# A change to a kernel

A Trainium2 kernel in raw Bass. Each change is traced through the code before it is run; then its result is given, and at the end why.

## The inputs

The reference program's inputs, by name, type and shape:

~~~text
x: float32 [32, 32, 128]
ctx_1024: float32 [32, 257, 128]
L0_xattn_wq: float32 [128, 128]
L0_xattn_bq: float32 [128]
L0_xattn_wk: float32 [128, 128]
L0_xattn_bk: float32 [128]
L0_xattn_wv: float32 [128, 128]
L0_xattn_bv: float32 [128]
L0_xattn_wo: float32 [128, 128]
L0_xattn_bo: float32 [128]
L0_attn_WA: float32 [128, 128]
L0_attn_WB: float32 [128, 128]
L0_attn_WAf: float32 [128, 128]
L0_attn_WBf: float32 [128, 128]
L0_attn_w1: float32 [1, 128]
L0_attn_w2: float32 [1, 128]
L0_attn_b: float32 [1]
L0_attn_Wc: float32 [1, 128]
L0_ffn_gate_kernel: float32 [128, 8]
L0_ffn_w0: float32 [8, 128, 512]
L0_ffn_w1: float32 [8, 128, 512]
L0_ffn_wo: float32 [8, 512, 128]
~~~

## The kernel

This version passes the check below. Parts that the changes do not touch are left out, as marked.

~~~python
from contextlib import ExitStack
import concourse.bass as bass
from concourse import mybir
F32 = mybir.dt.float32
F32R = mybir.dt.float32r
BF16 = mybir.dt.bfloat16
F16 = mybir.dt.float16
I32 = mybir.dt.int32
U32 = mybir.dt.uint32
ALU = mybir.AluOpType
ACT = mybir.ActivationFunctionType
AX = mybir.AxisListType
B, SQ, D = 32, 32, 128
SKV = 257
KEYS = 256
H, HD = 16, 8
G, J = 4, 4
TOK = B * SQ
NT = TOK // 128
BPT = 128 // SQ
E, F, FC = 8, 512, 4
TOPK = 2
WALK = 5
PARTS = ((0, 3), (3, NT))
PART_TILES = tuple(hi - lo for lo, hi in PARTS)
PART_ROWS = tuple(TOPK * 128 * n for n in PART_TILES)
PART_SLOTS = tuple((rows + E * 127) // 128 for rows in PART_ROWS)
PART_FROM = (0, PART_SLOTS[0])
MOST_TILES, MOST_SLOTS = max(PART_TILES), max(PART_SLOTS)
SLOT_TILES = sum(PART_SLOTS)
# ... lines 31 to 45 left out
HEAD_GROUPS = ((0, 1), (1, 4), (4, 6), (6, 8))
LATE_TILES = (4, 8)
def build(nc, x, ctx_keys, ctx_last, weights, mix, mix_back, vectors, rows, gate, w01, wo, out):
    with ExitStack() as stack:
        def sb(name, shape, dt=F32):
            return stack.enter_context(nc.sbuf_tensor(name, shape, dt))
        def sem(name):
            return stack.enter_context(nc.semaphore(name))
# ... lines 54 to 70 left out
        plan = sb("plan", [128, E + MOST_TILES * E])
# ... lines 72 to 83 left out
        norm_ft = sb("norm_ft", [128, TOK])
# ... lines 85 to 98 left out
        neg_max = [sb(f"neg_max{n}", [128, G]) for n in range(2)]
# ... lines 100 to 115 left out
        pick = sb("pick", [128, TOPK, NT, E])
        chosen = sb("chosen", [128, NT, E], BF16)
        before = sb("before", [128, 128], BF16)
# ... lines 119 to 122 left out
        square = sb("square", [128, E, E])
        n_tiles = sb("n_tiles", [128, E])
        first_tile = sb("first_tile", [128, E])
        end_tile = sb("end_tile", [128, E])
        slot = sb("slot", [128, MOST_TILES, E])
# ... lines 128 to 130 left out
        slot_in_tile = sb("slot_in_tile", [128, TOPK, MOST_TILES], U32)
        row_back = sb("row_back", [128, TOPK, NT])
        slot_nos = sb("slot_nos", [128, 128], F16)
        in_tile = sb("in_tile", [128, TOPK, MOST_TILES, MOST_SLOTS])
        row_in_tile = sb("row_in_tile", [128, TOPK, MOST_TILES, MOST_SLOTS], F16)
        at_slot = sb("at_slot", [128, TOPK * MOST_TILES, 128], F16)
# ... lines 137 to 152 left out
        planes_sb = [pt_sb[c][:].rearrange("p t (n d) -> p (t n) d", d=D) for c in range(TOPK)]
        token_no = sb("token_no", [128, LATE_HI - LATE_LO, 128])
        late_token = [sb(f"late_token{n}", [128, 1]) for n in range(LATE)]
        late_at = [sb(f"late_at{n}", [128, LATE_HI - LATE_LO, 128]) for n in range(LATE)]
        out_sb = norm_tok
# ... lines 158 to 164 stand in the diff
        o_bank = bank[7]
        x_in = [sem(f"x_in{n}") for n in range(2)]
        w_in, vec_in, row_in, gate_in, last_in = (
            sem(n) for n in ("w_in", "vec_in", "row_in", "gate_in", "last_in"))
        ctx_in = [sem(f"ctx_in{n}") for n in range(CTX_BUFS)]
        mix_in, expert_in = sem("mix_in"), sem("expert_in")
        table_stored = [sem(f"table_stored{g}") for g in range(2)]
        w01_in = [sem(f"w01_in{n}") for n in range(W01_BUFS)]
        slot_in = [sem(f"slot_in{n}") for n in range(SLOT_BUFS)]
        y_stored = [sem(f"y_stored{n}") for n in range(Y_BUFS)]
        plane_in = [sem(f"plane_in{n}") for n in range(3)]
        planes_added, sum_ready, out_done = sem("planes_added"), sem("sum_ready"), sem("out_done")
        kv_done, kv_ready, kv_bias_ready, k_last_ready, qbd_ready = (
            sem(n) for n in ("kv_done", "kv_ready", "kv_bias_ready", "k_last_ready", "qbd_ready"))
        scores_done, max_ready, probs_ready, pt_done, pt0_ready, pt1_ready = (
            sem(n) for n in ("scores_done", "max_ready", "probs_ready", "pt_done", "pt0_ready", "pt1_ready"))
        last_kept, pv_done, o_masked_ready, o_half_ready, o_added = (
            sem(n) for n in ("last_kept", "pv_done", "o_masked_ready", "o_half_ready", "o_added"))
        masks_ready, scales_ready, scale_rows_ready, spread_done, spread_read, att_ready = (
            sem(n) for n in ("masks_ready", "scales_ready", "scale_rows_ready", "spread_done", "spread_read", "att_ready"))
        slot_turned, slot_ft_ready, gate_half_done, up_half_done, silu_ready, hid_ready = (
            sem(n) for n in ("slot_turned", "slot_ft_ready", "gate_half_done", "up_half_done",
                             "silu_ready", "hid_ready"))
        meta_kept = sem("meta_kept")
        token_no_ready, zero_ready, planes_cleared, late_at_ready, late_spread = (
            sem(n) for n in ("token_no_ready", "zero_ready", "planes_cleared", "late_at_ready", "late_spread"))
        y_done, y_ready = sem("y_done"), sem("y_ready")
        pool_step, dve_step = sem("pool_step"), sem("dve_step")
        consts_ready, xbo_ready, blocks_ready, mix_ready = (
            sem(n) for n in ("consts_ready", "xbo_ready", "blocks_ready", "mix_ready"))
        ctx_first_in = sem("ctx_first_in")
        head_var, head_shift, late_normed, head_turned, head_ft_ready, head_q_done, head_q_ready = (
            sem(n) for n in ("head_var", "head_shift", "late_normed", "head_turned", "head_ft_ready", "head_q_done", "head_q_ready"))
        head_normed = [sem(f"head_normed{n}") for n in range(2)]
        late_ft_ready, late_q_ready, first_q_ready = sem("late_ft_ready"), sem("late_q_ready"), sem("first_q_ready")
        kl_done, kl_ready = sem("kl_done"), sem("kl_ready")
        var1_ready, norm1_ready, sum_kept, z_ready, edge_ready, gate_log_ready, gate_ready = (
# ... lines 202 to 208 stand in the diff
            sem(n) for n in ("empty_ready", "twin_ready", "row_w_ready", "tile_expert_ready"))
        in_tile_ready, row_in_tile_ready, at_slot_ready, slot_row_done, slot_row_ready = (
            sem(n) for n in ("in_tile_ready", "row_in_tile_ready", "at_slot_ready", "slot_row_done", "slot_row_ready"))
        residual_in_bank, first_out_ready = sem("residual_in_bank"), sem("first_out_ready")
        block = stack.enter_context(nc.Block())
        def tile(t):
            return slice(t * 128, (t + 1) * 128)
        def walks(b):
# ... lines 217 to 226 stand in the diff
        def edge_tile(i):
            return edge_ft[:, BPT * (i % 4):BPT * (i % 4 + 1), :]
        def turn_bank(s):
            return bank[4] if s < PART_SLOTS[0] else bank[7]
        def part_of(s):
            return 0 if s < PART_SLOTS[0] else 1
# ... lines 233 to 247 left out
        def _(sp):
# ... lines 249 to 272 left out
            def store_rows(g):
                lo, hi = PARTS[g]
                sp.wait_ge(twin_ready, (PARTS[0][1], WALK + 1)[g])
                sp.wait_ge(row_w_ready, TOPK * (g + 1))
# ... lines 277 to 281 left out
            def load_w01(s):
                if s in PART_FROM:
                    sp.wait_ge(tile_expert_ready, PART_FROM.index(s) + 1)
                expert = sp.value_load(tile_expert[0:1, s:s + 1], min_val=0, max_val=E - 1)
                if s >= W01_BUFS:
                    sp.wait_ge(up_half_done, s - W01_BUFS + 1)
                sp.dma_start(w01_now[s % W01_BUFS][:], w01[bass.ds(expert, 1), :, :, :].rearrange("e p m f -> p (e m) f")
                             ).then_inc(w01_in[s % W01_BUFS], 16)
            def first_results():
                for s in range(PART_SLOTS[0] - Y_BUFS, PART_SLOTS[0]):
                    sp.wait_ge(y_stored[s % Y_BUFS], y_stores(s))
                lo, hi = PARTS[0]
                for c in range(TOPK):
                    sp.dma_start(planes_sb[c][:, lo:hi, :], plane_view(0, c)).then_inc(plane_in[0], 16)
            def store_first():
                lo, hi = PARTS[0]
                sp.wait_ge(first_out_ready, 1)
                sp.dma_start(out[128 * lo:128 * hi, :].rearrange("(t p) d -> p t d", p=128), out_sb[:, lo:hi, :]
# ... lines 300 to 312 stand in the diff
            for n in range(2):
                lo, hi = ends[n]
                for c in range(TOPK):
                    sp.dma_start(planes_sb[c][:, lo:hi, :], plane_view(1, c)[:, lo - LATE_LO:hi - LATE_LO, :]
# ... lines 317 to 324 left out
        def _(pool):
            steps = [0]
            def own(ins):
                steps[0] += 1
                ins.then_inc(pool_step, 1)
                pool.wait_ge(pool_step, steps[0])
            def head_inverse_roots(n):
# ... lines 332 to 335 left out
                else:
                    own(pool.tensor_tensor(rstd[:, t], var_eps[:, t], minus_half[:, t], ALU.pow))
                    pool.tensor_tensor(shift[:, t], minus_mean[:, t], rstd[:, t], ALU.mult).then_inc(head_shift, 1)
            def late_normalise(i):
                pool.tensor_scalar(norm_tok[:, i, :], x_tok[:, i, :], mean_var[:, i, 0:1], rstd[:, i:i + 1],
                                   ALU.subtract, ALU.mult).then_inc(late_normed, 1)
# ... lines 342 to 352 left out
            def expert_constants():
# ... lines 354 to 382 left out
                pool.affine_select(out=expert_before[:], in_=expert_before[:], compare_op=ALU.is_gt, fill=0.0,
                                   base=0, pattern=[[1, E], [-1, E]], channel_multiplier=0).then_inc(consts_ready, 1)
            def mix_constants():
# ... lines 386 to 394 left out
                pool.tensor_scalar(half_b[:], vec_sb[:, V_B], 0.5, None, ALU.mult).then_inc(mix_ready, 1)
            def normalise1(i):
                pool.wait_ge(var1_ready, i + 1)
                own(pool.tensor_tensor(rstd[:, i:i + 1], var_eps[:, i:i + 1], minus_half[:, i:i + 1], ALU.pow))
                pool.tensor_scalar(norm_tok[:, i, :], x1_tok[:, i, :], mean_var[:, i, 0:1], rstd[:, i:i + 1],
                                   ALU.subtract, ALU.mult).then_inc(norm1_ready, 1)
            def keep_sum(i):
                pool.wait_ge(norm1_ready, i + 1)
                pool.tensor_tensor(u_x1[:, i, :], norm_tok[:, i, :], x1_tok[:, i, :], ALU.add).then_inc(sum_kept, 1)
            def normalise2(i):
                pool.wait_ge(x2_var_ready, i + 1)
                own(pool.tensor_tensor(rstd[:, i:i + 1], var_eps[:, i:i + 1], minus_half[:, i:i + 1], ALU.pow))
                pool.tensor_scalar(rows_tok[:, i, 0, 0:D], x2_tok[:, i, :], mean_var[:, i, 0:1], rstd[:, i:i + 1],
                                   ALU.subtract, ALU.mult).then_inc(x3_ready, 1)
# ... lines 409 to 411 left out
            def row_weights(g):
                lo, hi = PARTS[g]
                pool.wait_ge(top_tanh_ready, g + 1)
                for c in range(TOPK):
                    pool.tensor_scalar(rows_tok[:, lo:hi, c, D], top_tanh[:, lo:hi], 0.5 - c, 0.5, ALU.mult, ALU.add
                                       ).then_inc(row_w_ready, 1)
            def rows_in_tiles(g):
                (lo, hi), n, slots = PARTS[g], PART_TILES[g], PART_SLOTS[g]
                pool.wait_ge(in_tile_ready, g + 1)
# ... lines 421 to 426 stand in the diff
                    pool.wait_ge(slot_row_ready, PART_FROM.index(s) + 1)
                if s >= SLOT_BUFS:
                    pool.wait_ge(slot_turned, s - SLOT_BUFS + 1)
                    pool.wait_ge(meta_kept, s - SLOT_BUFS + 1)
                pool.indirect_dma_start(slot_sb[s % SLOT_BUFS][:], None, table[part_of(s)],
                                        bass.IndirectOffsetOnAxis(slot_row[:, s:s + 1], 0)
                                        ).then_inc(slot_in[s % SLOT_BUFS], 16)
            def residual(i):
                pool.wait_ge(row_in, 16)
                pool.wait_ge(x_in[min(i, 1)], 16)
                pool.tensor_tensor(x1_tok[:, i, :], x_tok[:, i, :], row_sb[:, 0, :], ALU.add).then_inc(xbo_ready, 1)
            def last_key(b):
                if b >= KV_BUFS:
                    pool.wait_ge(scores_done, G * (b - KV_BUFS + 1))
                pool.tensor_copy(kv_sb[b % KV_BUFS][:, 0, KEYS:SKV], k_last[:, b:b + 1]).then_inc(k_last_ready, 1)
            def queries(i):
                if i >= 2:
                    pool.wait_ge(scores_done, G * BPT * (i - 1))
# ... lines 445 to 448 left out
                shape = [128, BPT, J, SQ]
# ... lines 450 to 453 left out
            def keep_last(b):
                pool.wait_ge(probs_ready, G * (b + 1))
                pool.tensor_copy(sum_last[:, 1, b, :], p_sb[b % 2][:, :, KEYS]).then_inc(last_kept, 1)
            def add_heads(b):
                pool.wait_ge(o_masked_ready, b + 1)
                m, h = o_masked[b % 2], o_half[b % 2]
                pool.tensor_tensor(h[:], m[:, 0:2, :], m[:, 2:4, :], ALU.add).then_inc(o_half_ready, 1)
                pool.wait_ge(o_half_ready, b + 1)
                pool.tensor_tensor(o_ft[:, SQ * b:SQ * (b + 1)], h[:, 0, :], h[:, 1, :], ALU.add).then_inc(o_added, 1)
            def spread_scales(i):
# ... lines 464 to 466 left out
                shape = [128, 2 * BPT * G, SQ]
                pool.tensor_tensor(scale_rows[:].rearrange("p s k g q -> p (s k g) q"),
                                   scales[:].rearrange("p s n -> p (s n)").unsqueeze(2).to_broadcast(shape),
                                   query_ident[:].unsqueeze(1).to_broadcast(shape), ALU.mult).then_inc(scale_rows_ready, 1)
# ... lines 471 to 475 left out
            for b in range(B + 2):
                if b + 2 < B:
                    last_key(b + 2)
                if 1 <= b <= B:
                    keep_last(b - 1)
# ... lines 481 to 487 stand in the diff
                    spread_scales(b // BPT - 1)
                if b in (0, 3):
                    head_inverse_roots(2 + b // 3)
# ... lines 491 to 496 left out
                for i in range(WALK):
# ... lines 498 to 501 left out
                    if b == BPT * i + 14:
                        normalise2(i)
                    if b == BPT * i + 15:
# ... lines 505 to 515 stand in the diff
                pool.wait_ge(y_ready, s + 1)
                if s == PART_FROM[1]:
                    pool.wait_ge(planes_cleared, 16 * TOPK)
                pool.indirect_dma_start(
                    planes[part_of(s)], bass.IndirectOffsetOnAxis(y_row[s % Y_BUFS][:], 0), y_sb[s % Y_BUFS][:], None,
                    bounds_check=last_row[part_of(s)], oob_is_err=False).then_inc(y_stored[s % Y_BUFS], 16)
            def end_part(s):
                if s == 0:
                    pool.wait_ge(var1_ready, WALK + 1)
                    pool.tensor_tensor(rstd[:, late], var_eps[:, late], minus_half[:, late], ALU.pow).then_inc(rstd_ready, 1)
                elif s == 2:
                    pool.wait_ge(norm1_ready, WALK + 1)
                    pool.tensor_tensor(u_x1[:, late, :], norm_tok[:, late, :], x1_tok[:, late, :], ALU.add
                                       ).then_inc(sum_kept, 1)
                elif s == 5:
                    pool.wait_ge(x2_var_ready, WALK + 1)
# ... lines 532 to 540 stand in the diff
            for s in range(SLOT_TILES):
                if 1 <= s <= STORED:
# ... lines 543 to 554 stand in the diff
                    own(pool.tensor_tensor(planes_sb[1][:, lo:hi, :], planes_sb[0][:, lo:hi, :], planes_sb[1][:, lo:hi, :],
                                           ALU.add))
                    pool.tensor_tensor(out_sb[:, lo:hi, :], planes_sb[1][:, lo:hi, :], x2_tok[:, lo:hi, :], ALU.add
                                       ).then_inc(first_out_ready, 1)
            for n, t in enumerate((slice(LATE_LO, LATE_MID), slice(LATE_MID, LATE_HI))):
                pool.wait_ge(plane_in[1 + n], 16 * TOPK)
                pool.tensor_tensor(planes_sb[1][:, t, :], planes_sb[0][:, t, :], planes_sb[1][:, t, :], ALU.add
                                   ).then_inc(planes_added, 1)
        @block.scalar
        def _(act):
# ... lines 565 to 575 left out
            def head_features(n, src):
                act.wait_ge(head_turned, n + 1)
                t = slice(128 * HEAD_GROUPS[n][0], 128 * HEAD_GROUPS[n][1])
                act.activation(norm_ft[:, t], src, ACT.Copy).then_inc(head_ft_ready, 1)
# ... lines 580 to 584 left out
            act.activation(v_last[:], s_bank[0][:, B:2 * B], ACT.Copy).then_inc(kl_ready, 1)
            def softmax(b):
# ... lines 587 to 589 left out
                for g in range(G):
                    act.wait_ge(max_ready, G * b + g + 1)
# ... lines 592 to 609 left out
            for b in range(B + 1):
# ... lines 611 to 616 left out
                for i in range(WALK):
                    if b == BPT * i + 12:
                        act.wait_ge(o_masked_ready, b - 1)
                        act.wait_ge(mix_ready, 1)
                        act.activation(z_tile(i, 0).rearrange("p (k q) -> p k q", q=SQ)[:, :, 1:SQ],
                                       o_bank[:, 384:512].rearrange("p (k q) -> p k q", q=SQ)[:, :, 1:SQ],
# ... lines 623 to 629 stand in the diff
                    top_weights(0)
            def slot_features(s):
                act.wait_ge(slot_turned, s + 1)
                if s >= 2:
                    act.wait_ge(up_half_done, s - 1)
                act.activation(slot_ft[s % 2][:], turn_bank(s)[:, 0:128], ACT.Copy).then_inc(slot_ft_ready, 1)
            def end_part(s):
                if s == 2:
                    act.wait_ge(turned1, 1)
                    act.wait_ge(edge_ready, WALK + 1)
                    act.activation(z_ft[:, 128 * (WALK - 4):128 * (NT - 4)].rearrange("p (k q) -> p k q", q=SQ)[:, :, 1:SQ],
                                   bank[7][:, 0:128 * (NT - WALK)].rearrange("p (k q) -> p k q", q=SQ)[:, :, 1:SQ],
# ... lines 642 to 652 stand in the diff
            for s in range(SLOT_TILES):
                if s + 1 < SLOT_TILES:
                    slot_features(s + 1)
                act.wait_ge(gate_half_done, s + 1)
                if s >= 2:
                    act.wait_ge(hid_ready, s - 1)
                act.activation(silu_sb[s % 2][:], bank[s % 2][:], ACT.Silu).then_inc(silu_ready, 1)
                end_part(s)
        @block.tensor
        def _(pe):
# ... lines 663 to 665 left out
            def head_turn(n, dst):
                pe.wait_ge(head_normed[n], 1)
                first = HEAD_GROUPS[n][0]
# ... lines 669 to 671 left out
            def head_queries(n, dst):
                pe.wait_ge(head_ft_ready, n + 1)
                t = slice(128 * HEAD_GROUPS[n][0], 128 * HEAD_GROUPS[n][1])
                pe.matmul(dst, w_sb[:, W_Q], norm_ft[:, t], start=True, stop=True).then_inc(head_q_done, 1)
# ... lines 676 to 689 left out
            def scores(b):
# ... lines 691 to 696 left out
                for g in range(G):
                    if b >= 1:
                        pe.wait_ge(probs_ready, G * (b - 1) + g + 1)
                    rows = slice(SQ * g, SQ * (g + 1))
                    pe.matmul(s_bank[g][:, 0:SKV], qbd_sb[b // BPT % 2][rows, b % BPT, :, :].rearrange("p j q -> p (j q)"),
                              kv_sb[b % KV_BUFS][rows, 0, :], start=True, stop=True).then_inc(scores_done, 1)
            def turn_probs(b):
                pe.wait_ge(probs_ready, G * (b + 1))
# ... lines 705 to 734 left out
            def slot_rows(g, dst):
                n, slots = PART_TILES[g], PART_SLOTS[g]
# ... lines 737 to 743 left out
            def walk_products(b):
                steps = walks(b)
# ... lines 746 to 806 left out
            pe.matmul(s_bank[0][:, B:2 * B], w_sb[:, W_V], last_sb[:], start=True, stop=True).then_inc(kl_done, 1)
# ... lines 808 to 831 left out
            pe.wait_ge(o_masked_ready, B)
            spread(NT - 1)
            def end_part(s):
                late = range(WALK, NT)
                if s == 0:
                    pe.wait_ge(x1_kept, WALK + 1)
                    output_product(NT - 1, NT)
                elif s == 2:
                    pe.wait_ge(norm1_ready, WALK + 1)
                    for t in late:
                        last = pe.transpose(bank[7][:, tile(t - WALK)], norm_tok[:, t, :], ident[:])
                    last.then_inc(turned1, 1)
                elif s == 3:
                    pe.wait_ge(z_ready, WALK + 1)
                    pe.wait_ge(edge_ready, WALK + 1)
# ... lines 847 to 866 stand in the diff
                    pe.wait_ge(slot_ft_ready, PART_SLOTS[0])
                    for bk, lo, hi in ((4, LATE_LO, LATE_MID), (6, LATE_MID, LATE_HI)):
                        pe.matmul(bank[bk][:, 0:128 * (hi - lo)], ident[:], x2_tok[:, lo:hi, :].rearrange("p t d -> p (t d)"),
                                  start=True, stop=False, skip_group_check=True)
# ... lines 871 to 902 left out
            pe.wait_ge(expert_in, 16 * E)
            expert = {}
            def load_expert(s):
                if s in PART_FROM:
                    pe.wait_ge(tile_expert_ready, PART_FROM.index(s) + 1)
# ... lines 908 to 925 left out
        def _(dve):
            steps = [0]
            def own(ins):
                steps[0] += 1
                ins.then_inc(dve_step, 1)
                dve.wait_ge(dve_step, steps[0])
            def statistics(src, tiles, ready):
# ... lines 933 to 939 left out
                dve.tensor_scalar(var_eps[:, t], mean_var[:, t, 1], EPS, None, ALU.add).then_inc(ready, 1)
            def normalise(nth, src, dst, tiles, ready):
                dve.wait_ge(rstd_ready, nth)
# ... lines 943 to 946 left out
            def head_statistics(n):
# ... lines 948 to 958 left out
                dve.tensor_scalar(var_eps[:, t], mean_var[:, t, 1], EPS, None, ALU.add).then_inc(head_var, 1)
            def first_queries(batches):
# ... lines 961 to 963 left out
                shape = [128, J, SQ]
                for k in batches:
                    dve.scalar_tensor_tensor(
                        out=qbd_sb[0][:, k, :, :], in0=pt_bank[1][:, SQ * k:SQ * (k + 1)].unsqueeze(1).to_broadcast(shape),
                        scalar=vec_sb[:, V_BQ], in1=scaled_mask[:].unsqueeze(2).to_broadcast(shape),
                        op0=ALU.add, op1=ALU.mult).then_inc(first_q_ready, 1)
# ... lines 970 to 975 left out
            dve.tensor_scalar(kv_bias[:, 0, :], kv_bias[:, 0, :], vec_sb[:, V_BK], None, ALU.add).then_inc(kv_bias_ready, 1)
# ... lines 977 to 979 left out
            dve.tensor_reduce(head_mask[:], head_block[:].rearrange("p (g j) -> p j g", j=J), AX.X, ALU.add
                              ).then_inc(masks_ready, 1)
            dve.wait_ge(consts_ready, 1)
            dve.tensor_reduce(query_ident[:], ident[:].rearrange("p (j q) -> p q j", q=SQ), AX.X, ALU.add
                              ).then_inc(masks_ready, 1)
            dve.wait_ge(masks_ready, 2)
# ... lines 986 to 998 stand in the diff
                if b >= KV_BUFS:
                    dve.wait_ge(pv_done, b - KV_BUFS + 1)
                dve.tensor_tensor(kv_sb[b % KV_BUFS][:, :, 0:KEYS], kv_bank[:].rearrange("p (s k) -> p s k", s=2), kv_bias[:],
                                  ALU.add).then_inc(kv_ready, 1)
            def take_output(b):
# ... lines 1004 to 1009 left out
                if step == "turn":
                    dve.tensor_copy(norm_ft[:, tile(i)], o_bank[:, 384:512]).then_inc(late_ft_ready, 1)
# ... lines 1012 to 1015 left out
                shape = [128, J, SQ]
                dve.tensor_tensor(o_masked[b % 2][:], o_bank[:, 0:128].rearrange("p (j q) -> p j q", q=SQ),
                                  head_mask[:].unsqueeze(2).to_broadcast(shape), ALU.mult).then_inc(o_masked_ready, 1)
                finish_walks(b)
            def add_residual(tiles, src):
                dve.wait_ge(xbo_ready, tiles[-1] + 1)
                part = x1_tok[:, tiles[0]:tiles[-1] + 1, :].rearrange("p t d -> p (t d)")
                dve.tensor_tensor(part, src, part, ALU.add).then_inc(x1_kept, 1)
            def keep_mixed(tiles, src):
                first = slice(tiles[0], tiles[-1] + 1)
# ... lines 1026 to 1033 left out
            def gate_logits(tiles):
                first = slice(tiles[0], tiles[-1] + 1)
                dve.tensor_reduce(gate_in_log[:, first], gate_parts[:, first, :], AX.X, ALU.add).then_inc(gate_log_ready, 1)
            def mixed_rows(tiles, nth):
                first = slice(tiles[0], tiles[-1] + 1)
# ... lines 1039 to 1046 left out
            def best_two(tiles, logits, first=0):
                for t in tiles:
                    last = dve.max(top[:, t, :], logits[:, t - first, :])
                own(last)
                for t in tiles:
                    last = dve.max_index(top_at[:, t, :], top[:, t, :], logits[:, t - first, :])
                own(last)
            def choose(g):
                lo, hi = PARTS[g]
                dve.tensor_tensor(top_d[:, lo:hi], top[:, lo:hi, 0], top[:, lo:hi, 1], ALU.subtract).then_inc(top_ready, 1)
                dve.wait_ge(consts_ready, 12)
                te = [128, hi - lo, E]
# ... lines 1059 to 1083 stand in the diff
                own(dve.tensor_scalar(slot_in_tile[:, :, 0:n], slot_at[:, :, 0:n], 127, None, ALU.bitwise_and))
                dve.tensor_tensor(in_tile[:, :, 0:n, 0:slots], slot_tile[:, :, 0:n].unsqueeze(3).to_broadcast(ne),
                                  tile_no[:, 0:slots].unsqueeze(1).unsqueeze(1).to_broadcast(ne), ALU.is_equal
# ... lines 1087 to 1097 stand in the diff
                own(dve.tensor_tensor(end_tile[:], first_tile[:], n_tiles[:], ALU.add))
                own(dve.tensor_tensor(tile_after[:, 0:slots, :], tile_no[0:1, 0:slots].unsqueeze(2).to_broadcast(se),
                                      end_tile[0:1, :].unsqueeze(1).to_broadcast(se), ALU.is_ge))
                own(dve.tensor_reduce(tile_expert_f[:, 0:slots], tile_after[:, 0:slots, :], AX.X, ALU.add))
                dve.tensor_scalar(tile_expert[:, first:first + slots], tile_expert_f[:, 0:slots], float(E - 1), None, ALU.min
                                  ).then_inc(tile_expert_ready, 1)
            def name_rows(g, src):
                slots, first = PART_SLOTS[g], PART_FROM[g]
                dve.tensor_scalar(slot_row[:, first:first + slots], src[:, 0:slots], -1.0, float(PART_ROWS[g]), ALU.mult, ALU.add
                                  ).then_inc(slot_row_ready, 1)
            def read_walks(b):
                steps = walks(b)
                if "mix" in steps:
                    i = steps["mix"]
                    keep_mixed(range(i, i + 1), o_bank[:, 128:128 + D + 3])
# ... lines 1113 to 1118 stand in the diff
                if "turn1" in steps:
                    i = steps["turn1"]
                    dve.wait_ge(mix_ready, 2)
                    dve.tensor_copy(edge_tile(i)[:, :, 0:SQ:SQ - 1],
                                    o_bank[:, 384:512].rearrange("p (k q) -> p k q", q=SQ)[:, :, 0:SQ:SQ - 1]
# ... lines 1124 to 1130 left out
            def finish_walks(b):
                steps = walks(b)
                if "mix" in steps:
                    gate_logits(range(steps["mix"], steps["mix"] + 1))
                if "logits" in steps:
                    i = steps["logits"]
                    dve.wait_ge(logits_kept, i + 1)
                    best_two(range(i, i + 1), logits_sb[:, i:i + 1, :], i)
                    if i == PARTS[0][1] - 1:
                        choose(0)
                if "wo" in steps:
                    i = steps["wo"]
# ... lines 1143 to 1151 stand in the diff
                if i >= 1:
                    dve.wait_ge(scale_rows_ready, i)
                own(dve.reciprocal(scales[:, 0, :], sum_last[:, 0, BPT * i:BPT * (i + 1), :].rearrange("p k g -> p (k g)")))
                dve.tensor_tensor(scales[:, 1, :], scales[:, 0, :],
                                  sum_last[:, 1, BPT * i:BPT * (i + 1), :].rearrange("p k g -> p (k g)"), ALU.mult
                                  ).then_inc(scales_ready, 1)
            def scale_last(i):
                dve.wait_ge(spread_done, i + 1)
                dve.wait_ge(kl_ready, 1)
                shape = [128, BPT, SQ]
# ... lines 1162 to 1164 left out
            def scale_keys(i):
                dve.wait_ge(o_added, BPT * (i + 1))
                dve.tensor_tensor(keys_part[:], o_bank[:, 128:256], o_ft[:, tile(i)], ALU.mult).then_inc(spread_read, 1)
            def finish_tile(i):
                dve.wait_ge(spread_read, i + 1)
                dve.scalar_tensor_tensor(out=att_ft[:, tile(i)], in0=last_part[:], scalar=vec_sb[:, V_BV],
                                         in1=keys_part[:], op0=ALU.add, op1=ALU.add).then_inc(att_ready, 1)
# ... lines 1172 to 1174 left out
            for b in range(B + 2):
                finished = b // BPT - 1 if b % BPT == 3 and BPT <= b < B else None
# ... lines 1177 to 1194 left out
            late = range(WALK, NT)
# ... lines 1196 to 1199 left out
            def end_part(s):
                if s == 0:
                    dve.wait_ge(wo_done, 2)
                    add_residual(late[-1:], bank[6][:, tile(len(late) - 1)])
                    dve.wait_ge(x1_kept, WALK + 2)
                    statistics(x1_tok, late, var1_ready)
                elif s == 1:
                    normalise(1, x1_tok, {t: norm_tok[:, t, :] for t in late}, late, norm1_ready)
                elif s == 2:
                    dve.wait_ge(turned1, 1)
                    first = BPT * (WALK - 4)
                    dve.tensor_copy(edge_ft[:, first:first + BPT * len(late), 0:SQ:SQ - 1],
                                    bank[7][:, 0:128 * len(late)].rearrange("p (k q) -> p k q", q=SQ)[:, :, 0:SQ:SQ - 1]
                                    ).then_inc(edge_ready, 1)
                elif s == 4:
                    dve.wait_ge(mixed_done, 1)
                    keep_mixed(late, bank[6])
                    gate_logits(late)
                elif s == 5:
# ... lines 1219 to 1236 stand in the diff
                dve.wait_ge(slot_in[s % SLOT_BUFS], slot_loads(s))
                dve.tensor_copy(slot_meta[:, s, :], slot_sb[s % SLOT_BUFS][:, D:ROW]).then_inc(meta_kept, 1)
            def place_late(s):
                n = s - STORED
                dve.wait_ge(meta_kept, s + 1)
                own(dve.tensor_scalar(late_token[n][:], slot_meta[:, s, 1:2], float(128 * PART_TILES[1]), -float(128 * PART_TILES[1]), ALU.is_ge, ALU.mult))
                own(dve.tensor_tensor(late_token[n][:], late_token[n][:], slot_meta[:, s, 1:2], ALU.add))
                dve.wait_ge(token_no_ready, 1)
                dve.tensor_scalar(late_at[n][:], token_no[:], late_token[n][:], None, ALU.is_equal).then_inc(late_at_ready, 1)
            def weigh_output(s):
# ... lines 1247 to 1252 left out
                dve.tensor_scalar(y_sb[s % Y_BUFS][:], bank[5][:, 0:D], slot_meta[:, s, 0:1], None,
                                  ALU.mult).then_inc(y_ready, 1)
            keep_meta(0)
            for s in range(SLOT_TILES):
# ... lines 1257 to 1262 left out
                dve.tensor_tensor(hid_ft[s % 2][:].rearrange("p c r -> p (c r)"), silu_sb[s % 2][:], bank[2 + s % 2][:],
                                  ALU.mult).then_inc(hid_ready, 1)
# ... lines 1265 to 1304 left out
~~~

## The check

Each version is built for the chip and then run in the instruction-level simulator with its race detector on. The run must end, and the outputs must be finite and agree with the reference within bounds. A version can fail by a data race, a semaphore race, a deadlock, NaN or inf, wrong values, a read of memory that it has not written, or a refusal by the build. The simulator fills memory that was never written with NaN and refuses most reads of bytes that still belong to an earlier tile.

## Change 1, to the kernel above

~~~diff
--- before.py
+++ after.py
@@ -158,7 +158,9 @@
         zero_rows = sb("zero_rows", [128, D])
         planes = [nc.dram_tensor(f"planes{g}", (PART_ROWS[g], D), F32).ap() for g in range(2)]
         table = [nc.dram_tensor(f"table{g}", (PART_ROWS[g] + 1, ROW), F32).ap() for g in range(2)]
-        bank = [stack.enter_context(nc.psum_tensor(f"bank{n}", [128, 512], F32)) for n in range(8)]
+        both = stack.enter_context(nc.psum_tensor("both", [128, 2, 512], F32))
+        alone = [stack.enter_context(nc.psum_tensor(f"bank{n}", [128, 512], F32)) for n in (0, 1, 4, 5, 6, 7)]
+        bank = alone[0:2] + [both[:, n, :] for n in range(2)] + alone[2:6]
         s_bank = bank[0:4]
         pt_bank = bank[4:6]
         kv_bank = bank[6]
@@ -202,7 +204,8 @@
             sem(n) for n in ("var1_ready", "norm1_ready", "sum_kept", "z_ready", "edge_ready", "gate_log_ready", "gate_ready"))
         x2_var_ready, x3_ready, x3_ft_ready, top_ready, top_tanh_ready, chosen_ready = (
             sem(n) for n in ("x2_var_ready", "x3_ready", "x3_ft_ready", "top_ready", "top_tanh_ready", "chosen_ready"))
-        rstd_ready, logits_kept = sem("rstd_ready"), sem("logits_kept")
+        rstd_ready, logits_kept, picked, plan_kept, tiles_counted, slots_placed = (
+            sem(n) for n in ("rstd_ready", "logits_kept", "picked", "plan_kept", "tiles_counted", "slots_placed"))
         wo_done, x1_kept, turned1, mixed_done, turned2, logits_done, ranks_done = (
             sem(n) for n in ("wo_done", "x1_kept", "turned1", "mixed_done", "turned2", "logits_done", "ranks_done"))
         empty_ready, twin_ready, row_w_ready, tile_expert_ready = (
@@ -217,10 +220,10 @@
             steps = {}
             for i in range(WALK):
                 for name, behind in (("wo", 8), ("turn1", 10), ("mix", 11), ("turn2", 14), ("logits", 15)):
-                    if b == BPT * i + behind:
+                    if b == BPT * i + behind and b < B - 1:
                         steps[name] = i
             return steps
-        MIX_VECTORS_AT, RANKS_AT, SLOT_ROWS_AT = 9, 25, 28
+        MIX_VECTORS_AT, RANKS_AT, SLOT_ROWS_AT = 9, 25, 30
         def z_tile(i, shift):
             first = 128 * (i % 4) + shift
             return z_ft[:, first:first + 128]
@@ -300,13 +303,12 @@
                              ).then_inc(out_done, 16)
             store_rows(0)
             for s in range(SLOT_TILES):
+                load_w01(s)
                 if s == 11:
                     store_rows(1)
-                load_w01(s)
                 if s == 20:
                     first_results()
-                if s == 25:
-                    store_first()
+            store_first()
             for s in range(STORED - Y_BUFS, STORED):
                 sp.wait_ge(y_stored[s % Y_BUFS], y_stores(s))
             ends = ((LATE_LO, LATE_MID), (LATE_MID, LATE_HI))
@@ -421,6 +423,11 @@
                 pool.tensor_tensor(row_in_tile[:, :, 0:n, 0:slots], in_tile[:, :, 0:n, 0:slots],
                                    row_back[:, :, lo:hi].unsqueeze(3).to_broadcast([128, TOPK, n, slots]), ALU.mult
                                    ).then_inc(row_in_tile_ready, 1)
+            def choose_first():
+                lo, hi = PARTS[0]
+                pool.wait_ge(picked, 1)
+                pool.tensor_tensor(chosen[:, lo:hi, :], pick[:, 0, lo:hi, :], pick[:, 1, lo:hi, :], ALU.add
+                                   ).then_inc(chosen_ready, 1)
             def gather(s):
                 if s in PART_FROM:
                     pool.wait_ge(table_stored[PART_FROM.index(s)], 16 * (TOPK + 1))
@@ -481,7 +488,9 @@
                 if b % BPT == 1 and b + BPT < B:
                     queries(b // BPT + 1)
                 if b == B:
+                    gather(0)
                     spread_scales(NT - 1)
+                    gather(1)
                 if b >= 2:
                     add_heads(b - 2)
                 if b % BPT == 1 and BPT < b < B:
@@ -505,11 +514,10 @@
                         twin(i, i + 1, i + 1)
                 if b == RANKS_AT + 1:
                     row_weights(0)
-                if b == SLOT_ROWS_AT:
+                if b == RANKS_AT:
+                    choose_first()
+                if b == RANKS_AT + 5:
                     rows_in_tiles(0)
-                if b == B - 1:
-                    gather(0)
-                    gather(1)
             last_row = [pool.to_reg(rows - 1) for rows in PART_ROWS]
             late = slice(WALK, NT)
             def store(s):
@@ -532,9 +540,9 @@
                     pool.tensor_tensor(rstd[:, late], var_eps[:, late], minus_half[:, late], ALU.pow).then_inc(rstd_ready, 1)
                 elif s == 6:
                     twin(WALK, NT, WALK + 1)
-                elif s == 8:
+                elif s == 9:
                     row_weights(1)
-                elif s == 9:
+                elif s == 10:
                     rows_in_tiles(1)
             for s in range(2, SLOT_BUFS):
                 gather(s)
@@ -543,12 +551,12 @@
                     store(s - 1)
                 if s >= 1 and SLOT_BUFS <= s + SLOT_BUFS - 1 < PART_SLOTS[0]:
                     gather(s + SLOT_BUFS - 1)
+                if s > 11 and PART_FROM[1] + s - 8 < SLOT_TILES:
+                    gather(PART_FROM[1] + s - 8)
+                end_part(s)
                 if s == 11:
                     for n in range(4):
                         gather(PART_FROM[1] + n)
-                if s > 11 and PART_FROM[1] + s - 8 < SLOT_TILES:
-                    gather(PART_FROM[1] + s - 8)
-                end_part(s)
                 if s == 24:
                     lo, hi = PARTS[0]
                     pool.wait_ge(plane_in[0], 16 * TOPK)
@@ -623,7 +631,7 @@
                                        ACT.Copy).then_inc(z_ready, 1)
                     if b == BPT * i + 13:
                         gates(slice(i, i + 1), i + 1)
-                    if b == BPT * i + 16:
+                    if b == BPT * i + 16 and i < WALK - 1:
                         act.wait_ge(o_masked_ready, b - 1)
                         act.activation(norm_ft[:, tile(i)], o_bank[:, 256:384], ACT.Copy).then_inc(x3_ft_ready, 1)
                 if b == RANKS_AT:
@@ -642,11 +650,11 @@
                                    ACT.Copy).then_inc(z_ready, 1)
                 elif s == 4:
                     gates(slice(WALK, NT), WALK + 1)
-                elif s == 6:
+                elif s == 7:
                     act.wait_ge(turned2, 1)
                     act.activation(norm_ft[:, 128 * WALK:TOK], bank[7][:, 0:128 * (NT - WALK)], ACT.Copy
                                    ).then_inc(x3_ft_ready, 1)
-                elif s == 7:
+                elif s == 8:
                     top_weights(1)
             act.activation(table_loader[:], minus_half[:, 0:1], ACT.Silu)
             slot_features(0)
@@ -847,20 +855,20 @@
                     for t in late:
                         last = mix_products(t, bank[6][:, (D + 3) * (t - WALK):(D + 3) * (t - WALK + 1)])
                     last.then_inc(mixed_done, 1)
-                elif s == 6:
+                elif s == 7:
                     pe.wait_ge(x3_ready, WALK + 1)
                     for t in late:
                         last = pe.transpose(bank[7][:, tile(t - WALK)], rows_tok[:, t, 0, 0:D], ident[:])
                     last.then_inc(turned2, 1)
-                elif s == 7:
+                elif s == 8:
                     pe.wait_ge(x3_ft_ready, WALK + 1)
-                    for t in late:
-                        last = pe.matmul(bank[7][:, 384 + E * (t - WALK):384 + E * (t - WALK + 1)], norm_ft[:, tile(t)],
+                    for t in range(WALK - 1, NT):
+                        last = pe.matmul(bank[7][:, 384 + E * (t - WALK + 1):384 + E * (t - WALK + 2)], norm_ft[:, tile(t)],
                                          gate_sb[:], start=True, stop=True)
                     last.then_inc(logits_done, 1)
-                elif s == 8:
+                elif s == 9:
                     ranks(1, bank[6]).then_inc(ranks_done, 1)
-                elif s == 10:
+                elif s == 11:
                     slot_rows(1, bank[6]).then_inc(slot_row_done, 1)
                 elif s == PART_SLOTS[0] + 1:
                     pe.wait_ge(slot_row_ready, 2)
@@ -986,13 +994,20 @@
             dve.tensor_scalar(scaled_mask[:], head_mask[:], Q_SCALE, None, ALU.mult).then_inc(masks_ready, 1)
             first_queries(range(3))
             def maxima(b, finished=None):
-                for g in range(G):
+                single = G if b < 2 * BPT else G - 2
+                for g in range(single):
                     dve.wait_ge(scores_done, G * b + g + 1)
                     dve.tensor_reduce(neg_max[b % 2][:, g:g + 1], s_bank[g][:, 0:SKV], AX.X, ALU.max,
                                       negate=True).then_inc(max_ready, 1)
                     if finished is not None and g == 0:
                         scale_last(finished)
                     if finished is not None and g == 2:
+                        scale_keys(finished)
+                if single < G:
+                    dve.wait_ge(scores_done, G * (b + 1))
+                    dve.tensor_reduce(neg_max[b % 2][:, 2:4], both[:, :, 0:SKV], AX.X, ALU.max,
+                                      negate=True).then_inc(max_ready, 2)
+                    if finished is not None:
                         scale_keys(finished)
             def keys_values(b):
                 dve.wait_ge(kv_done, b + 1)
@@ -1059,25 +1074,36 @@
                 for c in range(TOPK):
                     last = dve.tensor_tensor(pick[:, c, lo:hi, :], expert_no[:].unsqueeze(1).to_broadcast(te),
                                              top_at[:, lo:hi, c:c + 1].to_broadcast(te), ALU.is_equal)
+                if g == 0:
+                    last.then_inc(picked, 1)
+                    return
                 own(last)
                 dve.tensor_tensor(chosen[:, lo:hi, :], pick[:, 0, lo:hi, :], pick[:, 1, lo:hi, :], ALU.add
                                   ).then_inc(chosen_ready, 1)
             def keep_ranks(g, src):
-                own(dve.tensor_copy(plan[:, 0:E + PART_TILES[g] * E], src[:, 0:E + PART_TILES[g] * E]))
-            def place_slots(g):
-                (lo, hi), n, slots, first = PARTS[g], PART_TILES[g], PART_SLOTS[g], PART_FROM[g]
-                ee, te, ne = [128, E, E], [128, n, E], [128, TOPK, n, slots]
+                dve.tensor_copy(plan[:, 0:E + PART_TILES[g] * E], src[:, 0:E + PART_TILES[g] * E]).then_inc(plan_kept, 1)
+            def count_tiles(g):
+                ee = [128, E, E]
+                dve.wait_ge(plan_kept, g + 1)
                 own(dve.tensor_tensor(square[:], plan[:, 0:E].unsqueeze(2).to_broadcast(ee),
                                       tile_starts[:].unsqueeze(1).to_broadcast(ee), ALU.is_gt))
-                own(dve.tensor_reduce(n_tiles[:], square[:], AX.X, ALU.add))
+                dve.tensor_reduce(n_tiles[:], square[:], AX.X, ALU.add).then_inc(tiles_counted, 1)
+            def place_slots(g):
+                (lo, hi), n = PARTS[g], PART_TILES[g]
+                ee, te = [128, E, E], [128, n, E]
+                dve.wait_ge(tiles_counted, g + 1)
                 own(dve.tensor_tensor(square[:], n_tiles[:].unsqueeze(1).to_broadcast(ee), expert_before[:], ALU.mult))
                 own(dve.tensor_reduce(first_tile[:], square[:], AX.X, ALU.add))
                 own(dve.scalar_tensor_tensor(out=slot[:, 0:n, :], in0=first_tile[:].unsqueeze(1).to_broadcast(te),
                                              scalar=128.0, in1=plan[:, E:E + n * E].rearrange("p (t e) -> p t e", e=E),
                                              op0=ALU.mult, op1=ALU.add))
-                for c in range(TOPK):
-                    last = dve.tensor_tensor(pick[:, c, lo:hi, :], pick[:, c, lo:hi, :], slot[:, 0:n, :], ALU.mult)
-                own(last)
+                dve.tensor_tensor(pick[:, :, lo:hi, :], pick[:, :, lo:hi, :],
+                                  slot[:, 0:n, :].unsqueeze(1).to_broadcast([128, TOPK, n, E]), ALU.mult
+                                  ).then_inc(slots_placed, 1)
+            def cut_slots(g):
+                (lo, hi), n, slots = PARTS[g], PART_TILES[g], PART_SLOTS[g]
+                ne = [128, TOPK, n, slots]
+                dve.wait_ge(slots_placed, g + 1)
                 own(dve.tensor_reduce(slot_of[:, :, 0:n], pick[:, :, lo:hi, :], AX.X, ALU.add))
                 own(dve.tensor_copy(slot_at[:, :, 0:n], slot_of[:, :, 0:n]))
                 dve.tensor_scalar(slot_tile[:, :, 0:n], slot_at[:, :, 0:n], 7, None, ALU.logical_shift_right)
@@ -1087,11 +1113,11 @@
                                   ).then_inc(in_tile_ready, 1)
             def slot_ones(g):
                 n = PART_TILES[g]
-                for c in range(TOPK):
-                    for t in range(n):
-                        last = dve.tensor_scalar(at_slot[:, n * c + t, :], slot_nos[:], slot_in_tile[:, c, t:t + 1], None,
-                                                 ALU.is_equal)
-                last.then_inc(at_slot_ready, 1)
+                shape = [128, TOPK, n, 128]
+                dve.tensor_tensor(at_slot[:, 0:TOPK * n, :].rearrange("p (c t) s -> p c t s", c=TOPK),
+                                  slot_nos[:].unsqueeze(1).unsqueeze(1).to_broadcast(shape),
+                                  slot_in_tile[:, :, 0:n].unsqueeze(3).to_broadcast(shape), ALU.is_equal
+                                  ).then_inc(at_slot_ready, 1)
             def name_tiles(g):
                 slots, first = PART_SLOTS[g], PART_FROM[g]
                 se = [1, slots, E]
@@ -1113,6 +1139,8 @@
                 if "logits" in steps:
                     i = steps["logits"]
                     dve.tensor_copy(logits_sb[:, i, :], o_bank[:, 264:264 + E]).then_inc(logits_kept, 1)
+                if steps.get("turn2") == WALK - 1:
+                    dve.tensor_copy(norm_ft[:, tile(WALK - 1)], o_bank[:, 256:384]).then_inc(x3_ft_ready, 1)
                 if "wo" in steps:
                     i = steps["wo"]
                     add_residual(range(i, i + 1), o_bank[:, 384:512])
@@ -1143,9 +1171,14 @@
                     dve.wait_ge(x1_kept, i + 1)
                     statistics(x1_tok, range(i, i + 1), var1_ready)
                 if b == RANKS_AT:
+                    count_tiles(0)
+                if b == RANKS_AT + 1:
                     place_slots(0)
-                if b == RANKS_AT + 1:
+                if b == RANKS_AT + 2:
+                    cut_slots(0)
+                if b == RANKS_AT + 3:
                     slot_ones(0)
+                if b == RANKS_AT + 4:
                     name_tiles(0)
             def scale_tile(i):
                 dve.wait_ge(last_kept, BPT * (i + 1))
@@ -1219,18 +1252,21 @@
                     mixed_rows(late, WALK + 1)
                 elif s == 6:
                     normalise(2, x2_tok, {t: rows_tok[:, t, 0, 0:D] for t in late}, late, x3_ready)
-                elif s == 7:
+                elif s == 8:
                     dve.wait_ge(logits_done, 1)
-                    best_two(late, bank[7][:, 384:384 + E * len(late)].rearrange("p (t e) -> p t e", e=E), WALK)
+                    best_two(range(WALK - 1, NT), bank[7][:, 384:384 + E * (len(late) + 1)].rearrange("p (t e) -> p t e", e=E),
+                             WALK - 1)
                     choose(1)
-                elif s == 8:
+                elif s == 9:
                     dve.wait_ge(ranks_done, 1)
                     keep_ranks(1, bank[6])
+                    count_tiles(1)
                     place_slots(1)
-                elif s == 9:
+                    cut_slots(1)
+                elif s == 10:
                     slot_ones(1)
                     name_tiles(1)
-                elif s == 10:
+                elif s == 11:
                     dve.wait_ge(slot_row_done, 1)
                     name_rows(1, bank[6])
             def keep_meta(s):
~~~

### Trace

**1. Hunks in order.**
- PSUM: `both` [128,2,512] is allocated first, then six single banks. `bank[2]` and `bank[3]` become views of `both`.
- Semaphores: `picked`, `plan_kept`, `tiles_counted`, `slots_placed` are added.
- `walks`: steps need b < 31. `SLOT_ROWS_AT` goes from 28 to 30.
- SP: `load_w01(s)` precedes `store_rows(1)`, and `store_first()` moves behind the loop.
- Pool: `choose_first` at b=25, `rows_in_tiles(0)` at b=30, gathers 0 and 1 at b=32. Late weights move to s=9 and rows to s=10. `end_part` precedes the part 1 gathers at s=11.
- ACT: the fifth `x3_ft_ready` copy is dropped. Late steps move to s=7 and 8.
- PE: late steps move to 7, 8, 9, 11, and logits cover tiles 4..7.
- DVE: `maxima` joins banks 2 and 3, `place_slots` is split in three, `slot_ones` becomes one instruction, `read_walks` copies tile 4, and late steps shift.

**2. PSUM.** One fp32 row of `both` is 2·512·4 = 4096 bytes, two banks. With six singles the total is 8 banks, or 16 KiB, which exactly fits. Each half of `both` is 2048 bytes, so a score matmul of 257 columns stays in one bank. `bank[2 + s % 2][:]` slices a view, and access patterns can be sliced.

**3. Joined maxima.** b=0 and b=7 give `single`=4, the old code. b=8 gives `single`=2: g=0 waits for 33, g=1 for 34, then the joint reduce waits for `G * (b + 1)`=36. b=31 waits for 128. The input is [128,2,257] and the output `neg_max[...][:, 2:4]` is [128,2], so the shapes agree. The Trainium skill's advanced-details page says one instruction may read several PSUM banks on trn2. Could ACT miss a count? `max_ready` goes 33, 34, 36, and its waits for 35 and 36 are both met after both columns are written. PE rewrites bank g only after `probs_ready` of the previous batch, which follows ACT's read, itself after the maximum. An increment of 2 on a compute instruction is unusual, but no printed line forbids it. `scale_last` still runs at g=0 and `scale_keys` once: at b=7 through g==2, at b=11 through the second branch.

**4. Walk steps.** For i=4: wo 24, turn1 26, mix 27, turn2 30, logits 31. Only logits is cut. Who supplies `norm_ft` tile 4? `if steps.get("turn2") == WALK - 1` copies `o_bank[:, 256:384]` at b=30. `x3_ft_ready` then comes from ACT four times, DVE once, ACT once at s=7. Could PE's wait for 4 be met by DVE's increment? DVE reaches batch 30 only after PE's products of batch 27, where that wait stands, so no. The late wait for 6 needs all six. The old queries that read tile 4 are long finished. `logits_kept` is waited on only up to 4 in printed lines.

**5. Late logits.** t=4..7 go to `bank[7]` columns 384..415, and `best_two(range(4, 8), ..., 4)` indexes 0..3. The transposes use columns 0..383. The source is [128,32] viewed as [128,4,8]. `choose(1)` covers tiles 3..7, and tile 3 had its top two at batch 27. Complete.

**6. `choose_first`.** DVE writes both `pick` planes for tiles 0..2 at batch 23 and increments `picked` on the last. Pool waits at b=25 and writes `chosen`. Both tiles are in SBUF and addition is legal on Pool. PE's ranks need `chosen_ready` 1. Is the in-place rewrite of `pick` safe against Pool's read? DVE rewrites only after `plan_kept` and `tiles_counted`, which follow PE's ranks, which follow `chosen_ready`. The rewrite is therefore ordered. `choose(1)` still increments `chosen_ready` second, and nobody waiting for 1 can still be waiting by then.

**7. Split placement.** `count_tiles(0)` at 25 waits `plan_kept` 1. `place_slots(0)` at 26 waits `tiles_counted` 1. `cut_slots(0)` at 27 waits `slots_placed` 1. Ones run at 28 and `name_tiles` at 29. For g=1 the waits are 2. Each read-after-write on `square`, `n_tiles`, `slot` and `pick` has a completion wait. The variables `slots` and `ne` moved with their users. The merged multiply is [128,2,n,8], three free dimensions, the same rank as the `in_tile` comparison.

**8. `slot_ones`.** Output rows 0..2n-1 split as c,t give n·c+t, the old index. The operands are F16 0..127 and U32 0..127. The VectorE page says integers convert to fp32, exact below 2^24, so equality holds. For g=0, `slot_in_tile[:, :, 0:3]` strides over 5 correctly.

**9. First part timing.** In_tile is ready at 27 and at_slot at 28. Pool forms rows at b=30, and `slot_rows(0)` follows at `SLOT_ROWS_AT`=30. Gather(0) at b=32 needs `slot_row_ready` 1, from batch 30. Does batch 30 on DVE need anything Pool does after gather(0)? Its `o_masked` buffer needs `add_heads(28)`, done at Pool b=30. No cycle there. Batch 30 also has turn2 in columns 256..383; the destination columns of `slot_rows(0)` are left out, so disjointness cannot be read.

**10. Part 1 timing.** `PART_SLOTS` is (12, 16), SLOT_TILES 28. The chain is:
- DVE 6 normalises, PE 7 turns, ACT 7 copies.
- PE 8 makes logits, DVE 8 chooses.
- PE 9 makes ranks, DVE 9 places.
- Pool 10 forms rows, DVE 10 makes ones and tile names.
- PE 11 makes slot rows, DVE 11 names them, Pool 11 gathers 12..15.

`load_w01(12)` needs tile names from DVE 10. SP's `store_rows(1)` needs weights from Pool 9. Both are available.

**11. The tight spot.** ACT at s=11 first runs `slot_features(12)`, which needs slot 12 turned, hence gathered, hence `slot_row_ready` 2. Only afterwards does it issue `silu` 11, which DVE's `hid` 11 needs. So DVE's `end_part(11)` has to precede `hid` 11, and PE's `end_part(11)` has to precede the turn of slot 12. Both call positions are left out. Formerly `name_rows` ran at 10, which tolerated either position. If the call stands behind `hid`, this is a hang. The printed lines leave it open.

**12. SP and Pool tails.** `first_out_ready` comes at Pool s=24 after `plane_in[0]`, issued by SP at s=20. `store_first` behind the loop blocks no weight load. Pool's `end_part` has no branch at 11 or later, so its move changes nothing.

**13. Weighing.** Every printed new access closes. The riskiest visible one is the joint two-bank reduce, closed by `dve.wait_ge(scores_done, G * (b + 1))`. The remaining threat is a deadlock at s=11, depending on unseen call order, then an overlap in `o_bank` at batch 30. The forecast is a pass, with hang as the chief alternative.

Verdict before the run: it passes the check (chance of passing: 62 in 100).

### Result

The version passed the check. It also gave the right result on a Trainium2 chip.

## Why change 1 passed

A near version failed with a data race:

~~~text
PsumBankConflict: PSUM bank conflict (core 0): PE WRITE(bank7) and the earlier Activation READ(bank7) both use PSUM bank 7, partitions 0-31, and nothing orders them: the earlier instruction is Activation instruction #220 and engine PE is only synchronized with Activation instructions through #219.
Prior Instruction I-1816 : ACT Activation wait:S[o_masked_ready]>=31 out=[dt.float32@norm_ft_set+512:[[1024, 128], [1, 128]]] in=[dt.float32@bank7_set+256:[[512, 128], [1, 128]], 0, 1, 0] func=ActivationFunctionType.Copy  update:S[x3_ft_ready]++1
[cut]
~~~

From that version to this one:

~~~diff
--- before.py
+++ after.py
@@ -632,5 +632,5 @@
                     if b == BPT * i + 13:
                         gates(slice(i, i + 1), i + 1)
-                    if b == BPT * i + 16:
+                    if b == BPT * i + 16 and i < WALK - 1:
                         act.wait_ge(o_masked_ready, b - 1)
                         act.activation(norm_ft[:, tile(i)], o_bank[:, 256:384], ACT.Copy).then_inc(x3_ft_ready, 1)
@@ -1140,4 +1140,6 @@
                     i = steps["logits"]
                     dve.tensor_copy(logits_sb[:, i, :], o_bank[:, 264:264 + E]).then_inc(logits_kept, 1)
+                if steps.get("turn2") == WALK - 1:
+                    dve.tensor_copy(norm_ft[:, tile(WALK - 1)], o_bank[:, 256:384]).then_inc(x3_ft_ready, 1)
                 if "wo" in steps:
                     i = steps["wo"]
~~~

The fragile place is the read of `o_bank[:, 256:384]`, bank 7, for tile 4. Before the change, walk step "logits" for i=4 fell at b=31. PE's product there needs `norm_ft` tile 4, so likely it waited for ACT's copy; that wait is left out. The new bound `b < B - 1` removes the step, and the logits move to s=8.

The near version kept ACT's copy at b=32. PE's next printed wait on `x3_ft_ready` is then at s=8. The message shows the result: PE writes bank 7 while synchronised with ACT only through #219, the copy being #220. It does not name the PE instruction; likely it is the first product of `weigh_values(B - 1)`, before `spread(NT - 1)`.

The passing version stops ACT at `i < WALK - 1` and lets DVE copy tile 4 at batch 30. DVE runs in order, and likely `read_walks` stands before the `o_masked_ready` increment of its batch (the call is left out). PE's `weigh_values(B - 1)` waits for `o_masked_ready` 31, so it covers the copy before its products; `pe.wait_ge(o_masked_ready, B)` needs all 32 increments and covers it before `spread(NT - 1)` too. The PSUM skill page gives the rule: accesses by two engines to one bank and quadrant must be kept apart, whatever the columns; the message applies it.

The trace in hindsight. The forecast was right. Step 4 came nearest: it followed the moved copy, but checked only semaphore counts and `norm_ft`, never when PE may write bank 7 again. Step 13's "Every printed new access closes" is therefore unsupported.

Step 10: "`PART_SLOTS` is (12, 16), SLOT_TILES 28" is false: 1784 // 128 = 13 and 2296 // 128 = 17, total 30. "gathers 12..15" should be 13..16, and `load_w01(12)` should be `load_w01(13)`.

Step 11: "`slot_features(12)`, which needs ... `slot_row_ready` 2" is false: slot 12 belongs to part 0. ACT first needs part 1, slot 13, at s=12, so the supposed hang at s=11 falls away.

Steps 4, 9 and 11 leaned on left-out lines. The simulator run settles step 9's doubt for the checker.

To carry over. When a late step is removed from a pipelined walk, find which wait in it also released a shared PSUM bank, and check that the last reader of that bank is still ordered before the next TensorE write, on whichever engine that read now runs.
